# A change to a kernel

A Trainium2 kernel in raw Bass. Each change is traced through the code before it is run; then its result is given, and at the end why.

## The inputs

From the reference program:

~~~python
kernel_name = 'mk_metaformer_d1_conv_nhwc128_2ec4f1'
~~~

The reference program's inputs, by name, type and shape:

~~~text
x: float32 [4, 32, 128, 128]
L0_conv_key_w: float32 [1, 16, 16, 9, 2]
L0_conv_key_skip_w: float32 [1, 16]
L0_conv_key_skip_b: float32 [16]
L0_conv_query_w: float32 [1, 16, 16, 9, 2]
L0_conv_query_skip_w: float32 [1, 16]
L0_conv_query_skip_b: float32 [16]
L0_conv_value_w: float32 [1, 16, 16, 9, 2]
L0_conv_value_skip_w: float32 [1, 16]
L0_conv_value_skip_b: float32 [16]
L0_conv_proj_w: float32 [16, 1, 32, 17, 2]
L0_conv_proj_skip_w: float32 [16, 1]
L0_conv_proj_skip_b: float32 [1]
L0_conv_norm1_g: float32 [1]
L0_conv_norm1_b: float32 [1]
L0_conv_attn_norm_g: float32 [1]
L0_conv_attn_norm_b: float32 [1]
L0_conv_norm2_g: float32 [1]
L0_conv_norm2_b: float32 [1]
L0_conv_mixer_w1: float32 [1, 1, 32, 17, 2]
L0_conv_mixer_skip_w1: float32 [1, 1]
L0_conv_mixer_skip_b1: float32 [1]
L0_conv_mixer_norm_g1: float32 [1]
L0_conv_mixer_norm_b1: float32 [1]
L0_conv_mixer_w2: float32 [1, 1, 32, 17, 2]
L0_conv_mixer_skip_w2: float32 [1, 1]
L0_conv_mixer_skip_b2: float32 [1]
L0_conv_mixer_norm_g2: float32 [1]
L0_conv_mixer_norm_b2: float32 [1]
L0_conv_mixer_out_g: float32 [1]
L0_conv_mixer_out_b: float32 [1]
L0_ffn_W: float32 [128, 128]
L0_ffn_V: float32 [128, 128]
L0_ffn_gamma: float32 [128]
L0_ffn_beta: float32 [128]
~~~

## The kernel

This version passes the check below. Parts that the changes do not touch are left out, as marked.

~~~python
from contextlib import ExitStack
import numpy as np
import concourse.bass as bass
from concourse import mybir
F32 = mybir.dt.float32
I32 = mybir.dt.int32
ALU = mybir.AluOpType
ACT = mybir.ActivationFunctionType
AX = mybir.AxisListType
NT, H, W = 128, 128, 128
NB, TB = 4, 32
NH, HG = 16, 4
MH, MW = 32, 16
MODES = MW * 2 * MH
LH, LW = 16, 8
NF = 65
PIX = H * W
# ... lines 18 to 31 stand in the diff
GUESS = 0.5
Q = H // STEPS
CHUNKS = TB * Q
# ... lines 35 to 41 stand in the diff
ROW_AT = {n: (i, 1) for i, n in enumerate(SCALARS)}
for _i, _n in enumerate(["query_skip_w", "key_skip_w", "value_skip_w", "proj_skip_w"]):
    ROW_AT[_n] = (len(SCALARS) + NH * _i, NH)
# ... lines 45 to 48 left out
def constants():
    n = np.arange(128)
    def func(f, k):
# ... lines 52 to 58 stand in the diff
        edge[:, 0, i] = func(f, k) * half[i]
        edge[:, 1, i] = {"c": 1, "s": -1}[f] * func("s" if f == "c" else "c", k) * half[i]
# ... lines 61 to 64 left out
    modes = np.zeros((2, 64, 2, 2, 16))
    for w in range(1, 17):
        c, sn = FUNCS.index(("c", w)), FUNCS.index(("s", w))
        modes[0, c, :, 0, w - 1] = 1
        modes[0, sn, :, 1, w - 1] = -1
# ... lines 70 to 79 stand in the diff
    basis17 = np.concatenate([cw, sw[:, 1:]], 1) / 128
    fr = np.zeros((128, 128))
    fr[:64] = np.concatenate([ch.T, -sh.T], 0)
    block = np.zeros((128, 512))
    for j in range(4):
        block[32 * j:32 * j + 16, 128 * j:128 * j + 128] = 2 * cw.T[1:17]
# ... lines 86 to 92 stand in the diff
        x += p.shape[1]
    return np.concatenate(out, 1).astype(np.float32), at
CONST, CONST_AT = constants()
def metaformer(nc, t, out):
# ... lines 97 to 100 left out
    with ctx:
# ... lines 102 to 105 left out
        PS = ctx.enter_context(nc.psum_tensor("PS", [128, 8, 512], F32))
        CST = sb("CST", [128, CONST.shape[1]])
        def const(name):
# ... lines 109 to 120 stand in the diff
        BIG3 = sb("BIG3", [128, PIX])
        SML = sb("SML", [128, 2624])
        FLAG = sb("FLAG", [1, 1], I32)
        def flat(a):
            n = 1
            for k in a.shape:
                n *= k
            names = "abcde"[:len(a.shape)]
            v = a.rearrange(" ".join(names) + " -> (" + " ".join(names) + ")") if len(names) > 1 else a
            return v.unsqueeze(0)
# ... lines 131 to 143 stand in the diff
        w_key = wcp[:, 1376:1664].rearrange("n (h w v) -> n h w v", h=LH, v=2)
        w_qry = wcp[:, 1664:1952].rearrange("n (h w v) -> n h w v", h=LH, v=2)
        wy = BIG3[0:NH, 10276:11812].rearrange("n (w k h) -> n w k h", k=3, h=MH)
# ... lines 147 to 150 left out
        qk_c = SML[0:NH, 0:512].rearrange("n (k w h) -> n k w h", k=4, h=LH)
        mqt = BIG3[:, 11940:11956]
        mqn = BIG3[:, 11956:11972]
        xlow = SML[:, 0:256].rearrange("t (v w h) -> t v w h", v=2, w=LW)
# ... lines 155 to 160 stand in the diff
        gf = BIG3[:, 12416:12544]
# ... lines 162 to 166 left out
        g_s = BIG3[:, 1536:1664]
        cbd = BIG3[:, 1664:1792]
        cf = BIG3[:, 1792:1920]
# ... lines 170 to 173 left out
        ssum = BIG3[:, 2128:2144]
# ... lines 175 to 182 stand in the diff
        x_mix = BIG3[:, 5632:5632 + 512 * MIX_RING].rearrange("t (k w h) -> t k w h", k=MIX_RING, h=H)
        zt = BIG3[0:64, 0:4096].rearrange("k (t p) -> k t p", p=32)
        ta1 = BIG3[:, 4096:8192].rearrange("k (g n) -> k g n", n=H)
        y_m = BIG3[:, 8192:9216]
        ma = BIG3[:, 9216:10240]
# ... lines 188 to 202 left out
        ts = BIG3[:, 10336:11872].rearrange("t (w k h) -> t w k h", k=3, h=MH)
# ... lines 204 to 206 left out
        cft = SML[:, 1024:1152]
        acft = SML[:, 1152:1280]
        ln_r = SML[:, 1024:1152]
        ln_b = SML[:, 1152:1280]
        w_t = SML[:, 1280:1408]
        v_t = SML[:, 1408:1536]
# ... lines 213 to 220 left out
        ln_tmp = SML[:, 2496:2624].rearrange("p (k v) -> p k v", v=16)
        bn_st = SML[:, 1984:2176].rearrange("p (g c) -> p g c", c=6)
        scn = {}
        def s(name):
            if name not in scn:
                scn[name] = len(scn)
                assert len(scn) <= 54
            return sc[:, scn[name]:scn[name] + 1]
        def prm(name):
            a, n = ROW_AT[name]
            return PRM[:, a:a + n]
        def modes(a):
# ... lines 233 to 235 left out
        wy_rows = nc.dram_tensor("wy_rows", [NH, 3 * MW * MH], F32).ap()
        xn_tok = nc.dram_tensor("xn_rows", [NT, H, W], F32).ap()
        xn_row = xn_tok.rearrange("t h w -> h t w")
        sems = {}
        def S(name):
            if name not in sems:
                sems[name] = sem(name)
            return sems[name]
        def bank(k):
            return PS[:, k, :]
        cx_ps = PS[:, 0:2, :].rearrange("t a n -> t (a n)")
# ... lines 247 to 253 stand in the diff
            u, j = n // 2, n % 2
# ... lines 255 to 272 left out
                    move(e, n).then_inc(S(name + ("_act" if act else "_dve")), 1)
# ... lines 274 to 282 stand in the diff
            yield slice(31, 16, -1), v[:, 1, :, :, 1:16]
            yield slice(16, 17), v[:, 1, :, :, 0:1]
# ... lines 285 to 332 left out
        def _(sp):
            n = CONST_AT["edge"][0]
            sp.dma_start(CST[:, 0:n], t["const"][:, 0:n]).then_inc(S("basis_in"), 16)
            for c in range(XC):
# ... lines 337 to 379 stand in the diff
            for g in range(G4):
                if g >= 3:
                    sp.wait_ge(S("xa"), g - 2)
                sp.dma_start(stage[:, g % 3, :, :],
                             x_row[:, 4 * g:4 * g + 4, :]).then_inc(S(f"stage_in{g % 3}"), 16)
            for g in range(G4):
                sp.wait_ge(S("result"), g + 1)
# ... lines 387 to 393 stand in the diff
            def link(ins):
# ... lines 395 to 414 stand in the diff
            def a(part, k):
                return w_val[:, 8 * k:8 * k + 8, 1:9, part].rearrange("n h w -> n w h")
            for part in range(2):
                link(pool.tensor_scalar(wy[:, :, 1 + part, :], b(part), wv, None, ALU.mult))
            for k, lo in enumerate(lows):
# ... lines 420 to 425 left out
                for part in range(2):
                    o = wy[:, 0:LW, 1 + part, lo]
                    link(pool.tensor_scalar(tk, a(part, k), ps, None, ALU.mult))
                    pool.tensor_tensor(o, o, tk, ALU.add).then_inc(S("wy"), 1)
                    pool.wait_ge(S("wy"), 2 * k + part + 1)
            wy_re, wy_im = wy[:, :, 1, :], wy[:, :, 2, :]
# ... lines 432 to 438 stand in the diff
                    if g >= MIX_RING:
# ... lines 440 to 474 left out
        def _(pe):
            def mm(o, l, rhs, start=True, stop=True, **k):
                return pe.matmul(o, l, rhs, start=start, stop=stop, **k)
            def tr(o, i):
# ... lines 479 to 525 stand in the diff
            mm(PS[:, 4, 0:32], rx[0:64, 0, :], modes0_fn[0:64, :])
            mm(PS[:, 4, 32:64], rx[:, 16, :], modes_fn[:, 32:64])
            for k in range(1, 16):
                last = mm(PS[:, 4 + k // 8, 64 * (k % 8):64 * (k % 8) + 64], rx[:, k, :], modes_fn)
            last.then_inc(S("modes_filled"), 1)
# ... lines 531 to 544 stand in the diff
            pe.wait_ge(S("u_dve"), 3)
            pe.wait_ge(S("u_act"), 1)
            for n, (part, u) in enumerate(((0, u_rr), (1, u_ri), (1, u_ir), (0, u_ii))):
                for b in range(NB):
                    tb = slice(TB * b, TB * b + TB)
# ... lines 550 to 559 stand in the diff
                            rhs = v[:, :, 0::2, :] if a else v[:, :, 1:2, :].to_broadcast([128, 8, 2, MH])
# ... lines 561 to 591 stand in the diff
                if n % 4 == 0:
                    pe.wait_ge(S(f"z3_{i}"), n // 4 + 1)
                for p in range(4 * n, 4 * n + 4):
                    part, w = p // 16, p % 16
# ... lines 596 to 606 left out
            for g in range(32):
# ... lines 608 to 616 left out
                if g == 3:
                    pe.wait_ge(S("kap_dg"), 1)
                    mm(PS[:, 3, 0:128], ones, dg).then_inc(S("kap_filled"), 1)
# ... lines 620 to 686 left out
            for i in range(G4 + LAG_W):
# ... lines 688 to 702 left out
                if g >= 0:
# ... lines 704 to 706 left out
                    mm(bank(2 + g % 2), w_t, ln_w[:, g % 2]).then_inc(S("wx_filled"), 1)
            pe.wait_ge(S("bn"), G4)
            mm(PS[:, 7, 511:512], v_t, ones[:, 0:1]).then_inc(S("v_sum_filled"), 1)
            def sweep(n, k0, j0, turns):
                for dj in range(0 if j0 == 0 else 1, 2):
                    for g in range(GR):
                        if dj:
                            pe.wait_ge(S("state"), GR * k0 + g + 1)
                        else:
                            pe.wait_ge(S("start"), n * GR + (g + 1))
                        mm(sums(g, dj), v_t, at(y_s, g, j0) if dj else start(g)).then_inc(S("vy"), 1)
                def turn(i):
                    for dj in range(2):
                        for g in range(GR):
                            pe.wait_ge(S("state"), i * (2 * GR) + (GR * (k0 + dj) + g + 1 - GR))
                            mm(sums(g, dj), v_t, at(y_s, g, i * 2 + (j0 + dj - 1))).then_inc(S("vy"), 1)
                turns((STEPS - j0) // 2, turn)
            def judge(p):
                pe.wait_ge(S("gap"), 1)
                tr(PS[0:1, 0, 0:128], s("gap")).then_inc(S("gap_filled"), 1)
# ... lines 727 to 735 left out
        def _(act):
# ... lines 737 to 739 left out
            def root(o, i):
                roots[0] += 1
# ... lines 742 to 769 stand in the diff
            act.wait_ge(S("modes_filled"), 1)
            for part in range(2):
                for h, v in mode_parts():
                    last = act.activation(ts[:, :, 2 - 2 * part, h], v[:, :, part], ACT.Copy, scale=s("s1"))
                last.then_inc(S("ts"), 1)
# ... lines 775 to 778 left out
            act.wait_ge(S("rx_filled"), 8)
# ... lines 780 to 783 left out
            act.wait_ge(S("s_shift"), 1)
# ... lines 785 to 803 stand in the diff
                act.activation(x_mix[:, g % MIX_RING], columns(g), ACT.Copy).then_inc(S("x_mix_act"), 1)
            act.wait_ge(S("xt_in"), 16 * XC)
# ... lines 806 to 808 left out
            for g in range(32):
# ... lines 810 to 815 left out
                act.activation(a0[:, :, 4 * g:4 * g + 4],
                               PS[:, 4 + g % 4, :].rearrange("h (w t) -> h t w", w=4), ACT.Copy).then_inc(S("a0"), 1)
# ... lines 818 to 821 left out
            for i in range(G4 + LAG_M2):
                if i < G4:
                    act.wait_ge(S("u_sum"), i + 1)
                    v = four(m1, i)
                    act.activation(v, v, ACT.Gelu, bias=s("cu")).then_inc(S("m1"), 1)
# ... lines 827 to 841 left out
            for i in range(G4 + LAG_WX):
# ... lines 843 to 846 left out
                if 0 <= g < G4:
                    act.wait_ge(S("ln2_coef"), g // 4 + 1)
                    for n in range(4 * g, 4 * g + LN2_ACT[g % 2]):
                        last = act.activation(m1[:, n, :], a0[:, n, :], ACT.Identity,
                                              scale=ln_r[:, n:n + 1], bias=ln_b[:, n:n + 1])
# ... lines 852 to 866 left out
            def sweep(n, k0, j0, turns):
                for dj in range(2):
                    for g in range(GR):
                        if j0 and dj == 0:
                            act.activation(at(y_s, g, j0), wx_step[:, g, :, j0:j0 + 1, :], ACT.Sigmoid,
                                           scale=s("bs"), bias=s("bb_guess")).then_inc(S("state"), 1)
                        else:
                            act.wait_ge(S("vy_wx"), GR * (k0 + dj - 1) + g + 1)
                            act.activation(at(y_s, g, j0 + dj), sums(g, dj), ACT.Sigmoid,
                                           bias=s("bb")).then_inc(S("state"), 1)
                def turn(i):
                    for dj in range(2):
                        for g in range(GR):
                            act.wait_ge(S("vy_wx"), i * (2 * GR) + (GR * (k0 + dj - 1) + g + 1))
                            act.activation(at(y_s, g, i * 2 + (j0 + dj)), sums(g, dj),
                                           ACT.Sigmoid, bias=s("bb")).then_inc(S("state"), 1)
# ... lines 883 to 885 left out
        def _(dve):
            seq = [0]
            def link(ins):
                seq[0] += 1
                ins.then_inc(S("dve_seq"), 1)
                dve.wait_ge(S("dve_seq"), seq[0])
            TT, TS, STT = dve.tensor_tensor, dve.tensor_scalar, dve.scalar_tensor_tensor
            roots = [0]
            def ask_root(i, eps):
                TS(s("rt"), i, eps, None, ALU.add).then_inc(S("root_of"), 1)
# ... lines 896 to 898 left out
            def take_root(o, times=None):
                roots[0] += 1
                dve.wait_ge(S("root"), roots[0])
# ... lines 902 to 908 left out
            def ln_moments(c, src, rows, eps, keep):
# ... lines 910 to 919 left out
                TS(ln_tmp[:, c % 2, :], keep, eps, None, ALU.add).then_inc(S("root_of"), 1)
            def ln_coefs(c, done):
                roots[0] += 1
                dve.wait_ge(S("root"), roots[0])
                rs, b = ln_r[:, XR * c:XR * c + XR], ln_b[:, XR * c:XR * c + XR]
# ... lines 925 to 930 stand in the diff
                if c + 1 < XC:
# ... lines 932 to 940 stand in the diff
            TT(pswv, prm("proj_skip_w"), prm("value_skip_w"), ALU.mult)
            link(TT(aqk[:, 2, :], aqk[:, 2, :], wk, ALU.add))
            for part, (p, q, op) in enumerate((((0, 2), (1, 3), ALU.add), ((0, 3), (1, 2), ALU.subtract))):
# ... lines 944 to 947 left out
            link(TS(mqk[:, :, :], mqk[:, :, :], 128.0, None, ALU.mult))
# ... lines 949 to 960 stand in the diff
            dve.wait_ge(S("ts"), 2)
            for part in range(2):
# ... lines 963 to 965 left out
            TT(ts[:, :, 1, :], ts[:, :, 0, :], ts[:, :, 2, :], ALU.add).then_inc(S("ts"), 1)
# ... lines 967 to 972 stand in the diff
            TT(u_ri, mb, xb[1], ALU.mult).then_inc(S("u_dve"), 1)
# ... lines 974 to 980 stand in the diff
                tb = slice(TB * b, TB * b + TB)
                last = TS(g_c[tb, :], PS[tb, 6, 384 + TB * b:384 + TB * b + TB], sc[tb, scn["s1"]:scn["s1"] + 1],
                          None, ALU.mult)
            link(last)
            link(TT(stmp, wqk.unsqueeze(2).to_broadcast([128, NH, TB]),
                    g_c.unsqueeze(1).to_broadcast([128, NH, TB]), ALU.mult))
            dve.wait_ge(S("s_filled"), 1)
# ... lines 988 to 1035 stand in the diff
            TT(acft, cft, PS[:, 6, 384:512], ALU.mult).then_inc(S("acft"), 1)
            inv_root(s("rm"), s("x0"), EPS, prm("norm2_g"))
# ... lines 1038 to 1043 stand in the diff
            TT(zwm[:, :, 1, :], mam[:, :, 0, :], w1[:, 1], ALU.mult)
            TT(ztm[:, :, 0, :], mam[:, :, 1, :], w1[:, 1], ALU.mult)
# ... lines 1046 to 1051 left out
            dve.tensor_copy(kap, PS[:, 3, 0:NT]).then_inc(S("kap"), 1)
# ... lines 1053 to 1059 left out
            STT(o, zw.rearrange("t (w k) -> t w k", w=MW), s("f1"),
                ztmp.rearrange("t (w k) -> t w k", w=MW), ALU.mult, ALU.add).then_inc(S("z3_1"), 1)
            dve.wait_ge(S("z3_1"), 1)
            TS(z3_1[:, :, 0, :], z3_1[:, :, 2, :], -1.0, None, ALU.mult).then_inc(S("z3_1"), 1)
# ... lines 1064 to 1085 left out
            STT(dg, kap, float(W // 2), dg, ALU.mult, ALU.add).then_inc(S("rowsq"), 1)
# ... lines 1087 to 1247 left out
~~~

## The check

Each version is built for the chip and then run in the instruction-level simulator with its race detector on. The run must end, and the outputs must be finite and agree with the reference within bounds. A version can fail by a data race, a semaphore race, a deadlock, NaN or inf, wrong values, a read of memory that it has not written, or a refusal by the build. The simulator fills memory that was never written with NaN and refuses most reads of bytes that still belong to an earlier tile. The race detector takes semaphore waits and drains, with what follows from them, as order. Queue order serves between TensorE's matmuls and transposes, except in the row-tile case below; on another engine it does not order a compute instruction's write after an earlier compute instruction's read, whatever the distance. It also counts as data races, when nothing orders them, two engines on one PSUM bank and 32-partition quadrant, reads included; two matmuls from different row tiles of one tiling mode into one bank and quadrant; and two Pool instructions in which different Q7 cores both read or both write the same 16 partitions, the cores being counted from each operand's start partition. A wait on an engine's compute instruction covers its earlier compute instructions. Most reads of SBUF or PSUM bytes last written under another tensor's name are refused, padding included.

## Change 1, to the kernel above

~~~diff
--- before.py
+++ after.py
@@ -18,14 +18,17 @@
 LN_C_EPS, EPS = 1e-6, 1e-5
 XC = 8
 XR = H // XC
-LN_POOL = 9
+LN_POOL = [6, 8] + 6 * [10]
 G4 = NT // 4
 P2_T = 12
 P2_MOVE = 128
-P1_T, P1_MOVE = 7, 122
+P1_T = 4
+P1_N = NT // P1_T
 LN2_ACT = (4, 3)
 LAG_P2, LAG_M2 = 5, 7
 MIX_RING = 5
+WR_AFTER = [0, 0, 0, 0, 5, 10, 13, 16]
+XN_OUT = 4 * ["xn_0_3"] + 2 * ["xn_4_5"] + 2 * ["xn_6_7"]
 MIX_ACT = 4
 LAG_LN, LAG_TR, LAG_MV, LAG_W, LAG_WX, LAG_BN = 6, 7, 8, 9, 10, 12
 STEPS, BURN = 16, 8
@@ -35,7 +38,8 @@
 GR = NB
 TOL = 1e-5
 FUNCS = [("c", 0), ("c", 32)] + [("c", k) for k in range(1, 32)] + [("s", k) for k in range(1, 33)]
-ROWS = [("c", k) for k in range(33)] + [("s", k) for k in range(1, 33)]
+ROWS = ([("c", k) for k in range(33)] + [("s", k) for k in range(1, 33)]
+        + [("c", k) for k in range(33, 65)] + [("s", k) for k in range(33, 64)])
 SCALARS = ["norm1_g", "attn_norm_g", "attn_norm_b", "norm2_g", "norm2_b", "mixer_norm_g1",
            "mixer_norm_b1", "mixer_norm_g2", "mixer_out_g", "mixer_out_b", "mixer_skip_w1",
            "mixer_skip_b1", "mixer_skip_w2"]
@@ -52,7 +56,7 @@
         a = 2 * np.pi * n * k / 128
         return np.cos(a) if f == "c" else np.sin(a)
     half = np.array([2 ** -0.5 if f == "c" and k in (0, 32) else 1 for f, k in FUNCS])
-    basis = np.stack([func(f, k) * (2 ** -0.5 if (f, k) == ("c", 0) else 1) for f, k in ROWS], 1) / 128
+    basis = np.stack([func(f, k) * (2 ** -0.5 if f == "c" and k in (0, 64) else 1) for f, k in ROWS], 1) / 128
     gram = np.stack([func(f, k) for f, k in FUNCS[:64]], 1) / 128 * half[:64] * 16
     edge = np.zeros((128, 2, 64))
     for i, (f, k) in enumerate(FUNCS[:64]):
@@ -70,10 +74,6 @@
         modes[1, sn, :, 0, w - 1] = -1, 1
         modes[1, c, :, 1, w - 1] = -1, 1
     modes = modes.reshape(128, 64) / 16
-    modes0 = np.zeros((128, 32))
-    modes0[:64] = modes[:64, :32] * 2 ** 0.5
-    fold = np.zeros((128, 32))
-    fold[np.arange(128), np.arange(128) % 32] = 1
     aw = 2 * np.pi * np.outer(n, np.arange(17)) / 128
     cw, sw = np.cos(aw), np.sin(aw)
     col_modes = np.concatenate([cw, -sw, -sw, -cw, sw, cw], 1) / 128
@@ -86,7 +86,7 @@
         block[32 * j + 16:32 * j + 32, 128 * j:128 * j + 128] = 2 * sw.T[1:17]
     at, out, x = {}, [], 0
     for name, p in (("ident", np.eye(128)), ("basis", basis), ("gram", gram), ("edge", edge),
-                    ("modes", modes), ("modes0", modes0), ("fold", fold), ("col_modes", col_modes), ("basis17", basis17),
+                    ("modes", modes), ("col_modes", col_modes), ("basis17", basis17),
                     ("fr", fr), ("block", block), ("ones", np.ones((128, 128)))):
         at[name] = (x, p.shape[1])
         out.append(p)
@@ -109,12 +109,12 @@
             a, n = CONST_AT[name]
             return CST[:, a:a + n]
         ident, basis, gram_fn, edge_fn = const("ident"), const("basis"), const("gram"), const("edge")
-        modes_fn, modes0_fn, fold = const("modes"), const("modes0"), const("fold")
+        modes_fn = const("modes")
         col_modes, basis17 = const("col_modes"), const("basis17")
         def const_on(name, n):
             a = CONST_AT[name][0]
             return CST[:, a:a + n]
-        basis17_on, basis_on = const_on("basis17", P2_MOVE), const_on("basis", P1_MOVE)
+        basis17_on = const_on("basis17", P2_MOVE)
         fr, block_w, ones = const("fr"), const("block"), const("ones")
         BIG1 = sb("BIG1", [128, PIX])
         BIG2 = sb("BIG2", [128, PIX])
@@ -131,13 +131,14 @@
         x_t = BIG1[:, :].rearrange("t (h w) -> t h w", w=W)
         m1 = BIG1[:, :].rearrange("h (t w) -> h t w", w=W)
         y_s = BIG1[:, :].rearrange("d (q j t) -> d q j t", q=Q, t=NT)
-        u_rr, u_ri, u_ir, u_ii = [BIG1[:, 2048 * k:2048 * k + 2048].rearrange("m (n t) -> m n t", t=NT)
-                                  for k in range(4)]
+        rs = BIG1[:, :].rearrange("w (b f t) -> w b f t", b=NB, t=TB)
+        rs_f = rs.rearrange("w b f t -> w f b t")
         x_h = BIG2[:, :].rearrange("h (t w) -> h t w", w=W)
         a0 = BIG2[:, :].rearrange("h (t w) -> h t w", w=W)
+        rx = BIG2[:, 8192:12288].rearrange("f (j t) -> f j t", t=NT)
+        u_rr, u_ir, u_ri, u_ii = [tile[:, a:a + 2048].rearrange("m (n t) -> m n t", t=NT) for tile, a in (
+            (BIG2, 12288), (BIG2, 14336), (BIG2, 6144), (BIG3, 2144))]
         wr = BIG2[:, 0:6144].rearrange("p (g w k h) -> p g w k h", g=4, k=3, h=MH)
-        rx = BIG2[:, 8192:12288].rearrange("f (j t) -> f j t", t=NT)
-        rs = BIG3[:, 0:NF * NT].rearrange("w (f t) -> w f t", t=NT)
         wcp = BIG3[0:NH, 8320:8320 + 1088 + 3 * 288 + 2]
         w_proj = wcp[:, 0:1088].rearrange("n (h w v) -> n h w v", h=MH, v=2)
         w_val = wcp[:, 1088:1376].rearrange("n (h w v) -> n h w v", h=LH, v=2)
@@ -155,6 +156,8 @@
         xlow_t = SML[:, 256:512].rearrange("m (v t) -> m v t", v=2)
         edge_t = SML[0:64, 512:640]
         gx = SML[:, 640:768]
+        fold = BIG3[:, 11972:12004]
+        modes0_fn = BIG3[0:64, 12004:12036]
         row_var = SML[:, 1600:1728]
         pswv = BIG3[:, 12304:12320]
         PRM = BIG3[:, 12544:12544 + ROW_N]
@@ -175,8 +178,7 @@
         cx = BIG3[:, 14800:15824]
         sq_dump = BIG3[:, 0:1024]
         xrep = BIG3[:, 4192:10336].rearrange("p (b w k h) -> p b w k h", b=4, k=3, h=MH)
-        PROD_AT = [(BIG2, 8192), (BIG2, 9728), (BIG3, 10336), (BIG3, 2144),
-                   (BIG2, 6144), (BIG2, 11264), (BIG2, 12800), (BIG2, 14336)]
+        PROD_AT = [(BIG2, 6144 + 1536 * k) for k in range(6)] + [(BIG3, 10336), (BIG3, 2144)]
         def prod(n):
             tile, a = PROD_AT[n % 8]
             return tile[:, a:a + 1536].rearrange("p (w k h) -> p w k h", k=3, h=MH)
@@ -247,7 +249,6 @@
         y_ps = PS[:, 2:4, :].rearrange("t a n -> t (a n)")
         modes_ps = PS[:, 4:6, :].rearrange("t a n -> t (a n)")
         LN2_DVE = np.cumsum([LN2_ACT[g % 2] < 4 for g in range(G4)]).tolist()
-        P1_N = [min(P1_T, NT - P1_T * g) for g in range((NT + P1_T - 1) // P1_T)]
         P2_N = [min(P2_T, NT - P2_T * g) for g in range((NT + P2_T - 1) // P2_T)]
         X1_AT = {k: ((k - 1) // 7, 68 * ((k - 1) % 7)) for k in range(1, 16)} | {0: (2, 68), 16: (2, 102)}
         def four(x, n):
@@ -274,9 +275,8 @@
         def copy(e, o, i):
             return e.activation(o, i, ACT.Copy) if e is scalar_engine else e.tensor_copy(o, i)
         def move_rs(e, n):
-            k = P1_N[n]
-            return copy(e, rs[:, :, P1_T * n:P1_T * n + k],
-                        PS[:, n % 4, 0:NF * k].rearrange("w (t f) -> w f t", f=NF))
+            b, t = P1_T * n // TB, P1_T * n % TB
+            return copy(e, rs[:, b, :, t:t + P1_T], PS[:, n % 4, :].rearrange("w (t f) -> w f t", t=P1_T))
         def mode_parts():
             v = PS[:, 4:6, :].rearrange("t a (k s v w) -> t s w v (a k)", k=8, s=2, v=2)
             yield slice(0, 16), v[:, 0]
@@ -337,43 +337,39 @@
                 tokens = slice(XR * c, XR * c + XR)
                 sp.dma_start(x_h[:, tokens, :], x_row[:, tokens, :]).then_inc(S(f"x_in{c}"), 16)
             sp.dma_start(CST[:, n:], t["const"][:, n:]).then_inc(S("const_in"), 16)
-            for name, (a, n) in ROW_AT.items():
-                sp.dma_start(PRM[:, a:a + n], flat(t[name]).to_broadcast([128, n])).then_inc(S("prm"), 16)
-            sp.dma_start(wcp[:, 0:1088], t["proj_w"].rearrange("n o h w v -> n (o h w v)")).then_inc(S("w_in"), 16)
-            for name, a in (("value_w", 1088), ("key_w", 1376), ("query_w", 1664)):
-                sp.dma_start(wcp[:, a:a + 288], t[name].rearrange("o n h w v -> n (o h w v)")).then_inc(S("w_in"), 16)
-            sp.dma_start(wcp[:, 1952:1953], t["value_skip_w"].rearrange("o n -> n o")).then_inc(S("w_in"), 16)
-            sp.dma_start(wcp[:, 1953:1954], t["proj_skip_w"]).then_inc(S("w_in"), 16)
-            sp.dma_start(w_t, t["W"]).then_inc(S("w_in"), 16)
-            sp.dma_start(v_t, t["V"]).then_inc(S("w_in"), 16)
-            sp.dma_start(s("gamma"), t["gamma"].unsqueeze(1)).then_inc(S("w_in"), 16)
-            sp.dma_start(s("beta"), t["beta"].unsqueeze(1)).then_inc(S("w_in"), 16)
+            wr_next = 0
             for c in range(XC):
                 sp.wait_ge(S("ln_act"), c + 1)
                 sp.wait_ge(S("ln_pool"), c + 1)
                 tokens = slice(XR * c, XR * c + XR)
-                sp.dma_start(xn_row[:, tokens, :], x_h[:, tokens, :]).then_inc(S(f"xn_out{c}"), 16)
-            sp.wait_ge(S("wy3"), 2)
-            sp.dma_start(wy_rows, wy.rearrange("n w k h -> n (w k h)")).then_inc(S("wy_out"), 16)
-            sp.wait_ge(S("wy_out"), 16)
-            for c in range(3):
-                sp.wait_ge(S(f"xn_out{c}"), 16)
-            sp.wait_ge(S("gram"), 2)
-            for hg in range(NH // HG):
-                for n in range(HG):
-                    sp.dma_start(wr[TB * n:TB * n + TB, hg].rearrange("s w k h -> s (w k h)"),
-                                 wy_rows[HG * hg + n:HG * hg + n + 1, :].to_broadcast([TB, 3 * MW * MH])).then_inc(S("rep"), 16)
+                sp.dma_start(xn_row[:, tokens, :], x_h[:, tokens, :]).then_inc(S(XN_OUT[c]), 16)
+                if c == 2:
+                    sp.wait_ge(S("wy3"), 2)
+                    sp.dma_start(wy_rows, wy.rearrange("n w k h -> n (w k h)")).then_inc(S("wy_out"), 16)
+                if c == 4:
+                    sp.wait_ge(S("wy_out"), 16)
+                    sp.wait_ge(S("rs_filled"), 48 // P1_T)
+                    sp.wait_ge(S("xn_0_3"), 64)
+                for n in range(wr_next, WR_AFTER[c]):
+                    sp.dma_start(wr[TB * (n % HG):TB * (n % HG) + TB, n // HG].rearrange("s w k h -> s (w k h)"),
+                                 wy_rows[n:n + 1, :].to_broadcast([TB, 3 * MW * MH])).then_inc(S("rep_w"), 16)
+                wr_next = WR_AFTER[c]
             sp.wait_ge(S("ts"), 3)
-            sp.wait_ge(S("rx_filled"), 8)
-            sp.wait_ge(S("edge_t_filled"), 1)
             for b in range(NB):
                 for n in range(HG):
                     sp.dma_start(xrep[TB * n:TB * n + TB, b].rearrange("s w k h -> s (w k h)"),
-                                 ts[TB * b:TB * b + TB].rearrange("t w k h -> t (w k h)")).then_inc(S("rep"), 16)
-            sp.wait_ge(S("s_filled"), 1)
+                                 ts[TB * b:TB * b + TB].rearrange("t w k h -> t (w k h)")).then_inc(S("rep_x_01" if b < 2 else "rep_x_23"), 16)
+            for name in ("mixer_w1", "mixer_w2"):
+                a, n = ROW_AT[name]
+                sp.dma_start(PRM[:, a:a + n], flat(t[name]).to_broadcast([128, n])).then_inc(S("mixer_in"), 16)
+            sp.wait_ge(S("xn_0_3"), 64)
+            sp.wait_ge(S("xn_4_5"), 32)
+            sp.wait_ge(S("xn_6_7"), 32)
+            sp.wait_ge(S("rx_filled"), 8)
+            sp.wait_ge(S("edge_t_filled"), 1)
             for c in range(XC):
-                sp.wait_ge(S(f"xn_out{c}"), 16)
-            for c in range(XC):
+                if c % 2 == 0:
+                    sp.wait_ge(S("gram"), c // 2 + 1)
                 rows = slice(XR * c, XR * c + XR)
                 sp.dma_start(x_t[:, rows, :], xn_tok[:, rows, :]).then_inc(S("xt_in"), 16)
             sp.wait_ge(S("ma"), 1)
@@ -387,7 +383,6 @@
                 sp.dma_start(out_row[:, 4 * g:4 * g + 4, :],
                              a0[:, 4 * g:4 * g + 4, :]).then_inc(S("stored"), 16)
             sp.wait_ge(S("stored"), 16 * G4)
-        SMALL_IN = 10
         @block.gpsimd
         def _(pool):
             seq = [0]
@@ -395,20 +390,12 @@
                 seq[0] += 1
                 ins.then_inc(S("pool_seq"), 1)
                 pool.wait_ge(S("pool_seq"), seq[0])
-            for c in range(XC):
-                if c == XC - 2:
-                    pool.wait_ge(S("w_in"), 16 * SMALL_IN)
-                    for k, (wt, part) in enumerate(((w_qry, 0), (w_qry, 1), (w_key, 0), (w_key, 1))):
-                        last = pool.tensor_copy(qk_c[:, k, :, :], wt[:, :, 1:9, part].rearrange("n h w -> n w h"))
-                    last.then_inc(S("qk_c"), 1)
-                pool.wait_ge(S("ln_coef"), c + 1)
-                for n in range(XR * c, XR * c + LN_POOL):
-                    last = pool.tensor_scalar(x_h[:, n, :], x_h[:, n, :], ln_r[:, n:n + 1],
-                                              ln_b[:, n:n + 1], ALU.mult, ALU.add)
-                last.then_inc(S("ln_pool"), 1)
-            pool.memset(gf, 0.0).then_inc(S("gf_zero"), 1)
+            pool.wait_ge(S("w_in"), 16 * 6)
             wv, ps = wcp[:, 1952:1953], wcp[:, 1953:1954]
             lows = [slice(0, 8), slice(24, 32)]
+            for k, (wt, part) in enumerate(((w_qry, 0), (w_qry, 1), (w_key, 0), (w_key, 1))):
+                last = pool.tensor_copy(qk_c[:, k, :, :], wt[:, :, 1:9, part].rearrange("n h w -> n w h"))
+            last.then_inc(S("qk_c"), 1)
             def b(part, lo=None, w=MW):
                 v = w_proj[:, :, 1:1 + w, part] if lo is None else w_proj[:, lo, 1:1 + w, part]
                 return v.rearrange("n h w -> n w h")
@@ -432,7 +419,14 @@
             link(pool.tensor_tensor(wy[:, :, 0, :], wy_re, wy_im, ALU.add))
             pool.tensor_scalar(wy[:, :, 0, :], wy[:, :, 0, :], -1.0, None, ALU.mult).then_inc(S("wy3"), 1)
             pool.tensor_tensor(wy_im, wy_im, wy_re, ALU.subtract).then_inc(S("wy3"), 1)
-            pool.wait_ge(S("prod"), NH)
+            for c in range(XC):
+                pool.wait_ge(S("ln_coef"), c + 1)
+                for n in range(XR * c, XR * c + LN_POOL[c]):
+                    last = pool.tensor_scalar(x_h[:, n, :], x_h[:, n, :], ln_r[:, n:n + 1],
+                                              ln_b[:, n:n + 1], ALU.mult, ALU.add)
+                last.then_inc(S("ln_pool"), 1)
+            pool.memset(gf, 0.0).then_inc(S("gf_zero"), 1)
+            pool.wait_ge(S("prod"), 2 * NH)
             pool.wait_ge(S("xt_in"), 16 * XC)
             for g in range(32):
                 if g % MIX_ACT != MIX_ACT - 1:
@@ -479,47 +473,44 @@
                 n = i.partition_size() if callable(i.partition_size) else i.partition_size
                 return pe.matmul(o, i, ident[0:n, 0:n], is_transpose=True, start=True, stop=True)
             def gram(b, q0, q1):
-                tb = slice(TB * b, TB * b + TB)
                 for q in range(q0, q1):
-                    for j in range(4):
-                        v = x_h[:, tb, 4 * q + j]
-                        last = mm(PS[TB * j:TB * j + TB, 7, tb], v, v, q == 0, q == W // 4 - 1, skip_group_check=True)
-                if q1 == W // 4:
+                    v = rs[:, b, 4 * q:4 * q + 4, :].rearrange("w f t -> w (f t)")
+                    last = mm(PS[:, 7, 128 * b:128 * b + 128], v, v, q == 0, q == 31)
+                if q1 == 32:
                     last.then_inc(S("gram"), 1)
             pe.wait_ge(S("basis_in"), 16)
+            pe.wait_ge(S("ffn_in"), 16 * 4)
+            pe.wait_ge(S("qk_c"), 1)
+            for k in range(4):
+                tr(PS[:, 4, 16 * k:16 * k + 16], qk_c[:, k, :, :])
+            tr(PS[:, 5, 0:128], w_t)
+            tr(PS[:, 5, 128:256], v_t).then_inc(S("wt_filled"), 1)
             for c in range(XC):
                 pe.wait_ge(S("ln_act"), c + 1)
                 pe.wait_ge(S("ln_pool"), c + 1)
-                for n in range(XR * c, XR * c + XR):
-                    g, j = n // P1_T, n % P1_T
-                    if j == 0 and g >= 4:
-                        pe.wait_ge(S("rs"), g - 3)
-                    last = mm(PS[:, g % 4, NF * j:NF * j + P1_MOVE], x_h[:, n, :], basis_on)
-                    if j == P1_N[g] - 1:
-                        last.then_inc(S("rs_filled"), 1)
-                if c >= 2:
-                    gram((c - 2) // 2, 16 * (c % 2), 16 * (c % 2) + 16)
-                if c == XC - 2:
-                    pe.wait_ge(S("w_in"), 16 * SMALL_IN)
-                    pe.wait_ge(S("qk_c"), 1)
-                    for k in range(4):
-                        tr(PS[:, 4, 16 * k:16 * k + 16], qk_c[:, k, :, :])
-                    tr(PS[:, 5, 0:128], w_t)
-                    tr(PS[:, 5, 128:256], v_t).then_inc(S("wt_filled"), 1)
+                for n in range(4 * c, 4 * c + 4):
+                    if n >= 4:
+                        pe.wait_ge(S("rs"), n - 3)
+                    for j in range(P1_T):
+                        last = mm(PS[:, n % 4, 128 * j:128 * j + 128], x_h[:, P1_T * n + j, :], basis)
+                    last.then_inc(S("rs_filled"), 1)
+                if c >= 4:
+                    pe.wait_ge(S("rs"), 8)
+                    gram(0, 8 * c - 32, 8 * c - 24)
             pe.wait_ge(S("const_in"), 16)
             pe.wait_ge(S("vr"), 1)
             mm(PS[:, 6, 0:1], row_var, ones[:, 0:1]).then_inc(S("v0_filled"), 1)
-            pe.wait_ge(S("rs"), len(P1_N))
+            pe.wait_ge(S("rs"), P1_N)
             for j in range(8):
                 if j >= 4:
                     emptied(pe, "rx", j - 3)
                 for half in range(2):
                     o = PS[64 * half:64 * half + 64, j % 4, :]
                     f = 32 * half + 4 * j
-                    last = mm(o, gram_fn, rs[:, f:f + 4, :])
+                    last = mm(o, gram_fn, rs_f[:, f:f + 4])
                 last.then_inc(S("rx_filled"), 1)
             for k in range(2):
-                last = mm(PS[0:64, 6, 384:512], edge_fn[:, 64 * k:64 * k + 64], rs[:, 32 * k + 32, :], k == 0, k == 1)
+                last = mm(PS[0:64, 6, 384:512], edge_fn[:, 64 * k:64 * k + 64], rs[:, :, 32 * k + 32, :], k == 0, k == 1)
             last.then_inc(S("edge_t_filled"), 1)
             pe.wait_ge(S("wt"), 1)
             emptied(pe, "rx", 8)
@@ -531,14 +522,15 @@
             def low_gram(j0, j1):
                 for j in range(j0, j1):
                     f = rx[0:64 if j == 0 else 128, j, :]
-                    mm(PS[:, 7, 128:256], f, f, j == 0, False)
+                    mm(PS[:, 0, 0:128], f, f, j == 0, False)
             low_gram(0, 14)
             pe.wait_ge(S("xlow"), 1)
             tr(PS[:, 6, 0:128], xlow[:, 0, :, :])
             tr(PS[:, 6, 128:256], xlow[:, 1, :, :]).then_inc(S("xlow_filled"), 1)
             low_gram(14, 32)
             pe.wait_ge(S("edge_t"), 1)
-            mm(PS[:, 7, 128:256], edge_t, edge_t, False, True).then_inc(S("g_filled"), 1)
+            mm(PS[:, 0, 0:128], edge_t, edge_t, False, True).then_inc(S("g_filled"), 1)
+            gram(1, 0, 12)
             pe.wait_ge(S("g_s"), 1)
             tr(PS[:, 6, 384:512], g_s).then_inc(S("g_t_filled"), 1)
             pe.wait_ge(S("t0"), 1)
@@ -550,10 +542,10 @@
                     last = mm(PS[tb, 5, :], xlow_t[:, part, tb], u[:, :, tb], n == 0, n == 3,
                               skip_group_check=True)
             last.then_inc(S("s_filled"), 1)
-            def attend(hg):
-                pe.wait_ge(S("prod"), HG * (hg + 1))
-                for a in range(2):
-                    for k in range(2):
+            def attend(hg, ks=(0, 1)):
+                for k in ks:
+                    pe.wait_ge(S("prod"), 2 * HG * hg + HG * (k + 1))
+                    for a in range(2):
                         for b in range(NB):
                             tb = slice(TB * b, TB * b + TB)
                             v = prod(4 * hg + b)[:, 8 * k:8 * k + 8]
@@ -561,31 +553,39 @@
                             last = mm(PS[tb, 2 + k, :], prob_t[:, hg, tb], rhs, hg == 0 and a == 0,
                                       hg == 3 and a == 1, skip_group_check=True)
                 return last
-            gram(3, 0, 32)
+            gram(1, 12, 32)
+            gram(2, 0, 14)
             pe.wait_ge(S("prob"), 1)
             for k in range(4):
                 last = tr(PS[:, 4, 128 * k:128 * k + 128], prob[:, 4 * k:4 * k + 4, :])
             last.then_inc(S("pt_filled"), 1)
+            gram(2, 14, 26)
             pe.wait_ge(S("prob_t"), 1)
-            pe.wait_ge(S("gx"), 1)
-            for b in range(NB):
-                tb = slice(TB * b, TB * b + TB)
-                last = mm(PS[tb, 6, 256:288], fold, gx[:, tb])
-            last.then_inc(S("gf_filled"), 1)
             attend(0).then_inc(S("prod_used"), 1)
-            pe.wait_ge(S("gf"), 1)
             pe.wait_ge(S("cbd"), 1)
             tr(PS[:, 6, 0:128], cbd).then_inc(S("c_filled"), 1)
+            gram(2, 26, 32)
+            gram(3, 0, 6)
             attend(1).then_inc(S("prod_used"), 1)
             pe.wait_ge(S("cft"), 1)
-            tr(PS[:, 6, 128:256], cft)
-            mm(PS[:, 6, 256:384], cft, gf).then_inc(S("k1_filled"), 1)
+            tr(PS[:, 6, 128:256], cft).then_inc(S("cf_filled"), 1)
             for k in range(2):
                 last = mm(bank(k), cft, t0[:, 512 * k:512 * k + 512])
             last.then_inc(S("cx_filled"), 1)
+            gram(3, 6, 20)
             attend(2).then_inc(S("prod_used"), 1)
-            attend(3)
-            mm(PS[0:1, 6, 0:1], ones[0:1, 0:1], ones[0:1, 0:1]).then_inc(S("y_filled"), 1)
+            gram(3, 20, 32)
+            attend(3, [0])
+            pe.wait_ge(S("gx"), 1)
+            pe.wait_ge(S("cf"), 1)
+            for b in range(NB):
+                tb = slice(TB * b, TB * b + TB)
+                last = mm(PS[tb, 6, 0:32], fold, gx[:, tb])
+            last.then_inc(S("gf_filled"), 1)
+            attend(3, [1])
+            mm(PS[0:1, 7, 0:1], ones[0:1, 0:1], ones[0:1, 0:1]).then_inc(S("y_filled"), 1)
+            pe.wait_ge(S("gf"), 1)
+            mm(PS[:, 6, 256:384], cft, gf).then_inc(S("k1_filled"), 1)
             pe.wait_ge(S("dg"), 1)
             mm(PS[:, 6, 384:512], ones, dg).then_inc(S("bc_filled"), 1)
             def transposes(i, z3, n, zb):
@@ -742,28 +742,42 @@
                 act.wait_ge(S("root_of"), roots[0])
                 act.activation(o, i, ACT.Sqrt).then_inc(S("root"), 1)
             def spectra(c):
-                for n in range(len(P1_N)):
-                    if (P1_T * n + P1_N[n] - 1) // XR == c:
-                        act.wait_ge(S("rs_filled"), n + 1)
-                        move_rs(act, n).then_inc(S("rs"), 1)
-            for c in range(XC):
-                root(ln_r[:, XR * c:XR * c + XR], ln_tmp[:, c % 2, :])
-                act.wait_ge(S("ln_coef"), c + 1)
-                for n in range(XR * c + LN_POOL, XR * c + XR):
-                    last = act.activation(x_h[:, n, :], x_h[:, n, :], ACT.Identity,
-                                          scale=ln_r[:, n:n + 1], bias=ln_b[:, n:n + 1])
-                last.then_inc(S("ln_act"), 1)
-                if c:
-                    spectra(c - 1)
+                for n in range(4 * c, 4 * c + 4):
+                    act.wait_ge(S("rs_filled"), n + 1)
+                    move_rs(act, n).then_inc(S("rs"), 1)
+            for name, a, n, src in (
+                    ("w_in", 0, 1088, t["proj_w"].rearrange("n o h w v -> n (o h w v)")),
+                    ("w_in", 1088, 288, t["value_w"].rearrange("o n h w v -> n (o h w v)")),
+                    ("w_in", 1376, 288, t["key_w"].rearrange("o n h w v -> n (o h w v)")),
+                    ("w_in", 1664, 288, t["query_w"].rearrange("o n h w v -> n (o h w v)")),
+                    ("w_in", 1952, 1, t["value_skip_w"].rearrange("o n -> n o")),
+                    ("w_in", 1953, 1, t["proj_skip_w"])):
+                act.dma_start(wcp[:, a:a + n], src).then_inc(S(name), 16)
+            act.dma_start(w_t, t["W"]).then_inc(S("ffn_in"), 16)
+            act.dma_start(v_t, t["V"]).then_inc(S("ffn_in"), 16)
+            act.dma_start(s("gamma"), t["gamma"].unsqueeze(1)).then_inc(S("ffn_in"), 16)
+            act.dma_start(s("beta"), t["beta"].unsqueeze(1)).then_inc(S("ffn_in"), 16)
+            for name, (a, n) in ROW_AT.items():
+                if n <= NH:
+                    act.dma_start(PRM[:, a:a + n], flat(t[name]).to_broadcast([128, n])).then_inc(S("prm"), 16)
             act.wait_ge(S("wt_filled"), 1)
             act.activation(aqk.rearrange("m k n -> m (k n)"), PS[:, 4, 0:64], ACT.Copy)
             act.activation(w_t, PS[:, 5, 0:128], ACT.Copy)
             act.activation(v_t, PS[:, 5, 128:256], ACT.Copy).then_inc(S("wt"), 1)
+            root(ln_r[:, 0:XR], ln_tmp[:, 0, :])
+            for c in range(XC):
+                act.wait_ge(S("ln_coef"), c + 1)
+                for n in range(XR * c + LN_POOL[c], XR * c + XR):
+                    last = act.activation(x_h[:, n, :], x_h[:, n, :], ACT.Identity,
+                                          scale=ln_r[:, n:n + 1], bias=ln_b[:, n:n + 1])
+                last.then_inc(S("ln_act"), 1)
+                if c + 1 < XC:
+                    root(ln_r[:, XR * (c + 1):XR * (c + 2)], ln_tmp[:, (c + 1) % 2, :])
+                if c:
+                    spectra(c - 1)
             spectra(XC - 1)
             root(s("s1"), s("rt"))
-            for c in (4, 5):
-                act.wait_ge(S(f"xn_out{c}"), 16)
-            act.wait_ge(S("gram"), 3)
+            act.wait_ge(S("xn_4_5"), 32)
             empty(act, "rx", 0, 8, move_rx)
             act.wait_ge(S("s1"), 1)
             act.wait_ge(S("wy_out"), 16)
@@ -785,19 +799,24 @@
             act.activation(prob, scr, ACT.Exp).then_inc(S("s_exp"), 1)
             act.wait_ge(S("pt_filled"), 1)
             act.activation(prob_t.rearrange("p g t -> p (g t)"), bank(4), ACT.Copy).then_inc(S("prob_t"), 1)
-            act.wait_ge(S("gram"), 4)
-            act.activation(gx, PS[:, 7, 0:NT], ACT.Copy).then_inc(S("gx"), 1)
-            act.wait_ge(S("gf_filled"), 1)
-            act.wait_ge(S("gf_zero"), 1)
-            for b in range(NB):
-                tb = slice(TB * b, TB * b + TB)
-                last = act.activation(gf[tb, tb], PS[tb, 6, 256:288], ACT.Copy)
-            last.then_inc(S("gf"), 1)
             load_table(ACT.Sqrt)
             act.wait_ge(S("cx_filled"), 1)
             act.activation(cx, cx_ps, ACT.Copy).then_inc(S("cx"), 1)
             act.wait_ge(S("cx"), 1)
             act.activation(sq_dump, cx, ACT.Square, accum_out=s("p_cx")).then_inc(S("p_cx"), 1)
+            act.wait_ge(S("gram"), 4)
+            for i in range(4):
+                q = slice(TB * i, TB * i + TB)
+                last = act.activation(gx[q, :].rearrange("p (b t) -> p b t", b=NB),
+                                      PS[q, 7, :].rearrange("p (b i t) -> p b i t", b=NB, i=4)[:, :, i, :],
+                                      ACT.Copy, scale=256.0)
+            last.then_inc(S("gx"), 1)
+            act.wait_ge(S("gf_filled"), 1)
+            act.wait_ge(S("gf_zero"), 1)
+            for b in range(NB):
+                tb = slice(TB * b, TB * b + TB)
+                last = act.activation(gf[tb, tb], PS[tb, 6, 0:32], ACT.Copy)
+            last.then_inc(S("gf"), 1)
             act.wait_ge(S("ma"), 1)
             act.activation(ztmp, ma, ACT.Square, accum_out=s("p_ma")).then_inc(S("p_ma"), 1)
             def mix_columns(g):
@@ -925,6 +944,8 @@
                 link(dve.reciprocal(rs, rs))
                 STT(b, ln_tmp[:, 2 + c % 2, :], -0.5, rs, ALU.mult, ALU.mult).then_inc(S(done), 1)
                 dve.wait_ge(S(done), c + 1)
+            dve.wait_ge(S("basis_in"), 16)
+            dve.tensor_reduce(fold, ident.rearrange("p (i t) -> p t i", t=TB), AX.X, ALU.add)
             dve.wait_ge(S("x_in0"), 16)
             ln_moments(0, x_h, range(XR), LN_C_EPS, row_var)
             for c in range(XC):
@@ -932,9 +953,12 @@
                     dve.wait_ge(S(f"x_in{c + 1}"), 16)
                     ln_moments(c + 1, x_h, range(XR), LN_C_EPS, row_var)
                 ln_coefs(c, "ln_coef")
+            dve.wait_ge(S("const_in"), 16)
+            TS(modes0_fn, modes_fn[0:64, 0:32], 2 ** 0.5, None, ALU.mult)
             link(TT(row_var, row_var, ln_r, ALU.mult))
             TT(row_var, row_var, ln_r, ALU.mult).then_inc(S("vr"), 1)
             dve.wait_ge(S("wt"), 1)
+            dve.wait_ge(S("prm"), 16 * (len(ROW_AT) - 2))
             wq, wk = prm("query_skip_w"), prm("key_skip_w")
             TT(wqk, wq, wk, ALU.mult)
             TT(aqk[:, 0, :], aqk[:, 0, :], wq, ALU.add)
@@ -949,12 +973,10 @@
             link(TS(mqn, mqk[:, 1, :], -1.0, None, ALU.mult))
             dve.wait_ge(S("v0_filled"), 1)
             link(TS(s("v0"), PS[:, 6, 0:1], 1.0 / H, None, ALU.mult))
-            dve.wait_ge(S("prm"), 16 * len(ROW_AT))
+            dve.wait_ge(S("prm"), 16 * (len(ROW_AT) - 2))
             inv_root(s("s1"), s("v0"), EPS, prm("norm1_g"))
             dve.tensor_copy(s("x0"), s("s1")).then_inc(S("s1"), 1)
-            for c in (4, 5):
-                dve.wait_ge(S(f"xn_out{c}"), 16)
-            dve.wait_ge(S("gram"), 3)
+            dve.wait_ge(S("xn_4_5"), 32)
             empty(dve, "rx", 0, 8, move_rx)
             dve.wait_ge(S("edge_t_filled"), 1)
             dve.tensor_copy(edge_t, PS[0:64, 6, 384:512]).then_inc(S("edge_t"), 1)
@@ -967,6 +989,8 @@
             dve.wait_ge(S("xlow_filled"), 1)
             dve.tensor_copy(xlow_t.rearrange("m v t -> m (v t)"), PS[:, 6, 0:256]).then_inc(S("m_low"), 1)
             dve.wait_ge(S("m_low"), 1)
+            dve.wait_ge(S("xn_0_3"), 64)
+            dve.wait_ge(S("xn_6_7"), 32)
             mb = mqk[:, 0, :].unsqueeze(2).to_broadcast([128, NH, NT])
             xb = [xlow_t[:, k, :].unsqueeze(1).to_broadcast([128, NH, NT]) for k in range(2)]
             TT(u_rr, mb, xb[0], ALU.mult).then_inc(S("u_dve"), 1)
@@ -974,7 +998,7 @@
             mb = mqk[:, 1, :].unsqueeze(2).to_broadcast([128, NH, NT])
             TT(u_ir, mb, xb[0], ALU.mult).then_inc(S("u_dve"), 1)
             dve.wait_ge(S("g_filled"), 1)
-            TS(g_s, PS[:, 7, 128:128 + NT], s("s1"), None, ALU.mult).then_inc(S("g_s"), 1)
+            TS(g_s, PS[:, 0, 0:NT], s("s1"), None, ALU.mult).then_inc(S("g_s"), 1)
             dve.wait_ge(S("g_t_filled"), 1)
             dve.memset(cbd, 0.0)
             for b in range(NB):
@@ -988,48 +1012,53 @@
             link(TT(scr, stmp, PS[:, 5, :].rearrange("t (n s) -> t n s", s=TB), ALU.add))
             link(dve.tensor_reduce(smax, scr, AX.X, ALU.max))
             TT(scr, scr, smax.unsqueeze(2).to_broadcast([128, NH, TB]), ALU.subtract).then_inc(S("s_shift"), 1)
-            def products(hg, b0=0, b1=NB):
+            def products(hg, k0=0, b0=0, b1=None):
                 if hg >= 2:
                     dve.wait_ge(S("prod_used"), hg - 1)
-                for b in range(b0, b1):
-                    TT(prod(4 * hg + b), xrep[:, b], wr[:, hg], ALU.mult).then_inc(S("prod"), 1)
-            dve.wait_ge(S("rep"), 16 * 32)
-            products(0, 0, 1)
+                for k in range(k0, 2):
+                    w = slice(8 * k, 8 * k + 8)
+                    for b in range(b0 if k == k0 else 0, NB if k or b1 is None else b1):
+                        TT(prod(4 * hg + b)[:, w], xrep[:, b, w], wr[:, hg, w], ALU.mult).then_inc(S("prod"), 1)
+                    if b1 is not None:
+                        return
+            dve.wait_ge(S("rep_w"), 16 * NH)
+            dve.wait_ge(S("rep_x_01"), 32 * HG)
+            products(0, 0, 0, 2)
             dve.wait_ge(S("s_exp"), 1)
             link(dve.tensor_reduce(ssum, prob, AX.X, ALU.add))
             link(dve.reciprocal(ssum, ssum))
             TT(prob, prob, ssum.unsqueeze(2).to_broadcast([128, NH, TB]), ALU.mult).then_inc(S("prob"), 1)
             dve.wait_ge(S("prob"), 1)
-            products(0, 1)
+            dve.wait_ge(S("rep_x_23"), 32 * HG)
+            products(0, 0, 2)
             link(TT(stmp, prob, pswv.unsqueeze(2).to_broadcast([128, NH, TB]), ALU.mult))
             link(dve.tensor_reduce(c32, stmp.rearrange("t n s -> t s n"), AX.X, ALU.add))
             for b in range(NB):
                 tb = slice(TB * b, TB * b + TB)
                 last = dve.tensor_copy(cbd[tb, tb], c32[tb, :])
             last.then_inc(S("cbd"), 1)
-            for c in (3, 6, 7):
-                dve.wait_ge(S(f"xn_out{c}"), 16)
-            dve.wait_ge(S("gram"), 4)
             products(1)
             dve.wait_ge(S("c_filled"), 1)
             STT(cft, PS[:, 6, 0:NT], s("s1"), ident, ALU.mult, ALU.add).then_inc(S("cft"), 1)
+            dve.wait_ge(S("cf_filled"), 1)
+            dve.tensor_copy(cf, PS[:, 6, 128:256]).then_inc(S("cf"), 1)
+            products(2)
+            products(3)
+            dve.wait_ge(S("y_filled"), 1)
+            TT(ma, cx, y_ps, ALU.add).then_inc(S("ma"), 1)
+            dve.wait_ge(S("cf"), 1)
             dve.wait_ge(S("k1_filled"), 1)
-            link(dve.tensor_copy(cf, PS[:, 6, 128:256]))
             link(TT(k1x, PS[:, 6, 256:384], cf, ALU.mult))
             link(dve.tensor_reduce(s("q"), k1x, AX.X, ALU.add))
             link(TS(s("q"), s("q"), 1.0 / PIX, None, ALU.mult))
-            products(2)
-            products(3)
             dve.wait_ge(S("p_cx"), 1)
             link(STT(s("q"), s("p_cx"), -2.0, s("q"), ALU.mult, ALU.add))
-            dve.wait_ge(S("y_filled"), 1)
-            TT(ma, cx, y_ps, ALU.add).then_inc(S("ma"), 1)
-            link(dve.tensor_copy(y_m, y_ps))
             dve.wait_ge(S("ma"), 1)
             dve.wait_ge(S("p_ma"), 1)
             link(STT(s("va"), s("p_ma"), 2.0, s("q"), ALU.mult, ALU.add))
             inv_root(s("al"), s("va"), EPS, prm("attn_norm_g"))
             TS(dg, ident, s("al"), None, ALU.mult).then_inc(S("dg"), 1)
+            link(dve.tensor_copy(y_m, y_ps))
             link(TT(s("x0"), s("al"), s("al"), ALU.mult))
             link(TT(s("x0"), s("x0"), s("va"), ALU.mult))
             dve.wait_ge(S("bc_filled"), 1)
@@ -1038,6 +1067,7 @@
             link(TT(s("kappa"), s("rm"), prm("mixer_skip_w1"), ALU.mult))
             TS(dg, ident, s("kappa"), None, ALU.mult).then_inc(S("kap_dg"), 1)
             TT(s("sm"), s("rm"), s("al"), ALU.mult)
+            dve.wait_ge(S("mixer_in"), 32)
             w1 = prm("mixer_w1").rearrange("t (h w v) -> t v w h", v=2, w=17)[:, :, 1:17, :]
             mam, zwm, ztm, ym = modes(ma), modes(zw), modes(ztmp), modes(y_m)
             TT(zwm[:, :, 0, :], mam[:, :, 0, :], w1[:, 0], ALU.mult)
~~~

### Trace

1. Hunks in order.
- Constants: `LN_POOL` becomes a list, `P1_T = 4`, `P1_N = 32`; `WR_AFTER`, `XN_OUT` are new; `ROWS` grows to 33+32+32+31 = 128.
- `modes0` and `fold` leave the constant tensor for BIG3 columns 11972:12036.
- `rs` moves to all of BIG1; the four `u_*` to BIG2 and BIG3; `PROD_AT` is relaid.
- SP: small loads move to ACT; `rep` splits into `rep_w`, `rep_x_01`, `rep_x_23`; the `wr` loads interleave with `xn_row` stores; `mixer_in` is new.
- Pool: `qk_c` and `wy` run before the norm; the prod wait is 32.
- PE: `gram` works on `rs` in bank 7; `low_gram` moves to bank 0; `attend` is split by `k`; `gx`, `gf` and `k1` come later.
- ACT and DVE: matching moves; `ma` now precedes the `k1x` work; `y_m` follows `dg`.

2. Is the Gram arithmetic right? Each basis row has squared norm 64/128² = 1/256, with k = 0 and 64 scaled by 2^-0.5. So 128 orthogonal rows give G/256, and `scale=256.0` restores it. `v` is `(f t)`, four f by 32 t; the wanted 32x32 blocks lie at partitions 32i, columns 128b+32i. The ACT view `"p (b i t)"` at `i` takes exactly those, and `fold` sums over i. Values agree.

3. Bank 7 accumulation. `gram(0, 8c-32, 8c-24)` covers 0..8, 8..16, 16..24, 24..32 for c = 4..7. Then come gram(1) 0-12-32, gram(2) 0-14-26-32, gram(3) 0-6-20-32. The Trainium skill's PSUM page says `first_mm` clears bits of the whole bank; the groups run strictly one after another, so only finished groups lose bits. No other printed write hits bank 7 until the `y_filled` matmul, and that follows PE's `gx` wait. Data survives.

4. P1 loop. n = 0..3 fill banks 0..3; n = 4 waits `rs` 1; n = 31 waits `rs` 28. At c = 2, n = 8..11 need `rs` 5..8. ACT's `spectra(1)` moves groups 4..7 after `ln_act` 3, and `rs_filled` 5..8 came from c = 1. No cycle. `gram(0)` waits `rs` 8, tokens 0..31, which is block b = 0. `rs_f[:, f:f+4]` is 4x4x32 = 512 columns, matching one bank.

5. Can the new start deadlock? ACT issues its DMAs with no wait; Pool needs `w_in` 96 (six loads), PE needs `ffn_in` 64 (four loads) and `qk_c`. ACT waits `wt_filled`, then `root`. DVE's `ln_moments(0)` and `(1)` depend only on `basis_in` and the x loads. `root(c+1)` needs moments c+1, which DVE does before `ln_coefs(c)`. Nothing loops. `ident` lies in the `basis_in` portion.

6. `prm`: 13 scalars and 4 rows of 16 make 17. With two mixer rows `ROW_AT` has 19: 12544+77+2·1088 = 14797 fits below `cx` at 14800. `len(ROW_AT) - 2` matches, and `mixer_in` 32 is waited before `w1`.

7. BIG2 overwrites. `wr` takes 0:6144, tokens 0..47. SP at c = 4 waits `rs_filled` 12 (groups 0..11, the same tokens), `xn_0_3` 64 (all four stores) and `wy_out`. `WR_AFTER` then issues 5, 5, 3, 3 = 16 rows; `n // HG` and `n % HG` keep the old placement. `rx` takes tokens 64..95, covered by `xn_4_5` 32. `u_ri` (tokens 48..63), `u_rr` and `u_ir` (96..127) wait `xn_0_3` and `xn_6_7`; PE's reads precede `v0_filled`. Every DMA wait is for the full count, as the DMA page asks.

8. xrep without the old `rx_filled` wait: `rs` has left BIG3. Columns 8320:10274 overlap `wcp`, whose Pool reads end before `wy3` 2, waited by SP. `u_ii` ends at 4192, where `xrep` begins. Closed.

9. Products. Per hg, 2·4 = 8 increments. `products(0,0,0,2)` makes 2 and returns; `products(0,0,2)` makes 2+4. The total is 32, equal to Pool's wait. `attend` waits 8hg+4, then 8hg+8. Slots reuse at n%8, guarded by `prod_used` hg-1. Prods 0..5 cover 6144:15360, over `u_*` and `rx`; DVE has waited `s_filled`, after every PE read of those. Prod 6 over `ts` starts after `rep_x_23`. Prod 7 over `u_ii` is also after `s_filled`. In `attend`, the a = 0 matmul still starts each quadrant of bank 2+k first.

10. x_t loads over `rs`: chunk c covers 2048c, so c = 0,1 lie in block 0. The waits `gram` c//2+1, `rx_filled` 8 and `edge_t_filled` cover all readers. The DRAM rows are covered by 64+32+32.

11. Banks 0 and 6. `low_gram` in bank 0 follows `emptied(pe, "rx", 8)`; the next write there, `cx_filled`, follows `cft`, which is after DVE's `g_s` read. Bank 6: `cf_filled` follows `cft`; the fold matmuls wait `cf` and `gx`; `k1` waits `gf`; `bc_filled` waits `dg`, after the `k1x` read. No two engines overlap.

12. Does `ma` read `cx` unguarded, now that the `p_cx` wait is later? PE's `y_filled` follows its `gx` wait, and ACT wrote `cx` before `gx`; ordered. `ma` over `xrep`: `y_filled` follows `prod` 32, so DVE's own reads are ordered too.

13. The tail chain: ACT waits `cx_filled`, then `gram` 4. PE finishes gram(3) before waiting `gx`, and gives `y_filled` before waiting `gf`. DVE's `cf` comes before products(2). ACT gets `gf_filled`, then `ma`. No cycle.

14. New tiles. `fold` is written by DVE after `basis_in`; PE reads it behind `cf`, a later DVE increment. `modes0_fn` follows `const_in` and precedes `vr`, which PE waits. The reduce [128,32,4] to [128,32] is legal, and both matmul operands start at partition 0.

15. The later `y_m` copy reads banks 2 and 3. PE's printed bank-3 write waits `kap_dg`, after the copy. The placement of `stage`, `ztmp` and `k1x`, and whatever else uses BIG3 11972:12036, stand in left-out lines; `ma` now releases SP and ACT before `k1x` and PE's read of `gf`.

16. Weighing: no printed line yields a fault; counts, flags and lifetimes close. The riskiest access is the `ma` read of `cx` and the release it gives, closed for `cx` by `pe.wait_ge(S("gx"), 1)` before `y_filled`. The residual risk is in unprinted buffer placements. The forecast is a pass.

Verdict before the run: it passes the check (chance of passing: 79 in 100).

### Result

The version passed the check. It also gave the right result on a Trainium2 chip.

## Why change 1 passed

A near version failed with a data race:

~~~text
PsumBankConflict: PSUM bank conflict (core 0): PE WRITE(PS) and the earlier Activation READ(PS) both use PSUM bank 6, partitions 0-31, and nothing orders them: the earlier instruction is Activation instruction #165 and engine PE is only synchronized with Activation instructions through #164.
Prior Instruction I-2991 : ACT Activation wait:S[gf_zero]>=1 out=[dt.float32@BIG3_set+12416:[[16384, 32], [1, 32]]] in=[dt.float32@PS_set+3072:[[4096, 32], [1, 32]], 0, 1, 0] func=ActivationFunctionType.Copy 
[cut]
~~~

From that version to this one:

~~~diff
--- before.py
+++ after.py
@@ -584,5 +584,5 @@
             last.then_inc(S("gf_filled"), 1)
             attend(3, [1])
-            mm(PS[0:1, 6, 128:129], ones[0:1, 0:1], ones[0:1, 0:1]).then_inc(S("y_filled"), 1)
+            mm(PS[0:1, 7, 0:1], ones[0:1, 0:1], ones[0:1, 0:1]).then_inc(S("y_filled"), 1)
             pe.wait_ge(S("gf"), 1)
             mm(PS[:, 6, 256:384], cft, gf).then_inc(S("k1_filled"), 1)
~~~

The easiest place to break is the small matmul that signals `y_filled`. PE issues it after `gf_filled` and before `pe.wait_ge(S("gf"), 1)`. In that window ACT copies `PS[tb, 6, 0:32]` into `gf`, so bank 6 has a live reader.

The near version aimed this matmul at `PS[0:1, 6, 128:129]`. Its columns differ from the ones ACT reads, but the bank and the quadrant are the same. The message says so: a PE write against the earlier Activation read, bank 6, partitions 0-31. The printed instruction is #165, the copy that waits `gf_zero` and writes `BIG3_set+12416`, the start of `gf`. PE was synchronized only through #164.

This version writes `PS[0:1, 7, 0:1]`. The last readers of bank 7 are ACT's `gx` copies, and PE has already passed `pe.wait_ge(S("gx"), 1)` before the fold matmuls. The next bank-6 write, `k1_filled`, comes after the `gf` wait. Overwriting one element of bank 7 is harmless, because `gx` already holds the Gram data.

The deciding rule, that two engines conflict per bank and 32-partition quadrant whatever the columns, stands in the Trainium skill's PSUM page; the message names the shared bank and partitions. The passing version also gave the right result on a chip; no chip run of the near version is shown.

The trace in hindsight. The forecast was right. Step 3 decided it: the `y_filled` matmul in bank 7 "follows PE's `gx` wait". Step 11 orders the fold matmuls and `k1` in bank 6, but does not say that `y_filled` had to stay out of that bank between them. The last step named the `cx` read as the riskiest access, not this bank choice. Recounted and correct: 32 `prod` increments, `rs` waits up to 28, `WR_AFTER` steps 5, 5, 3, 3, and the sum 14797. Step 15 left the placement of `stage`, `ztmp`, `k1x` and other users of BIG3 11972:12036 to left-out lines; the passing run and the right chip result show no fault from them.

To carry over. When a dummy matmul that only signals is placed or moved between another matmul's signal and the wait for its reader, check its output by PSUM bank and 32-partition quadrant, not by columns, against every read that PE has not yet waited for.
